# Slot schedule of the x hi/lo splits on ScalarE and VectorE in the attention phase

A Trainium2 kernel in raw Bass, reviewed for correctness before it was run.

## The reference

~~~python
import numpy as np
import jax
import jax.numpy as jnp
def _softmax(x, axis=-1):
    return jax.nn.softmax(x, axis=axis)
def _gelu(x):
    return jax.nn.gelu(x, approximate=True)
def _silu(x):
    return jax.nn.silu(x)
def _sigmoid(x):
    return jax.nn.sigmoid(x)
def _layernorm(x, axis=-1, eps=1e-05):
    m = jnp.mean(x, axis=axis, keepdims=True)
    v = jnp.var(x, axis=axis, keepdims=True)
    return (x - m) / jnp.sqrt(v + eps)
def _scatter_add(tgt, idx, src, axis=0):
    return tgt.at[idx].add(src)
def _segment_sum(src, seg, n):
    return jax.ops.segment_sum(src, seg, n)
kernel_name = 'mk_xattn_seq_d1_seqx_r2_80a393'
def setup_inputs(seed: int=0):
    np.random.seed(seed)
    _w = jnp.asarray
    def _rec_inputs():
        import jax
        import jax.numpy as jnp
        _rk = jax.random.key(seed)
        x = -0.0002928 + 1 * jax.random.normal(jax.random.fold_in(_rk, 1), (16, 512, 512), jnp.float32)
        _lenS = 512 - jax.random.randint(jax.random.fold_in(_rk, 7), (16,), 0, max(1, 512 // 4) + 1, jnp.int32)
        _lenS2 = 512 - jax.random.randint(jax.random.fold_in(_rk, 8), (16,), 0, max(1, 512 // 4) + 1, jnp.int32)
        _ctx_1024P = jax.random.normal(jax.random.fold_in(_rk, 11), (16, 16, 512), jnp.float32)
        _ctx_1024c = jax.random.dirichlet(jax.random.fold_in(_rk, 511), 0.3 * jnp.ones((16,), jnp.float32), (16, 512))
        _ctx_1024t = jnp.einsum('bsk,bkd->bsd', _ctx_1024c, _ctx_1024P)
        _ctx_1024t = _ctx_1024t * jax.lax.rsqrt(jnp.mean(jnp.square(_ctx_1024t)) + 1e-12) * 0.953939
        ctx_1024 = -1.39393e-06 + 0.999914 * (_ctx_1024t + 0.3 * jax.random.normal(jax.random.fold_in(_rk, 611), (16, 512, 512), jnp.float32))
        return (x, ctx_1024)
    x, ctx_1024 = _rec_inputs()
    def _L0_xattn_setup():
        import jax, jax.numpy as jnp
        import numpy as np
        D_MODEL = 512
        N_HEADS = 16
        D_K = D_MODEL // N_HEADS
        D_FF = 2048
        B, S = (2, 1024)
        LN_EPS = 1e-05
        NEG_INF = -1e+30
        def layer_norm(x, g, b):
            mu = jnp.mean(x, axis=-1, keepdims=True)
            var = jnp.mean(jnp.square(x - mu), axis=-1, keepdims=True)
            return (x - mu) * jax.lax.rsqrt(var + LN_EPS) * g + b
        key = jax.random.key(seed)
        ks = jax.random.split(key, 16)
        sd = 0.02
        inp = {'query': jax.random.normal(ks[0], (B, S, D_MODEL), jnp.float32), 'key': jax.random.normal(ks[1], (B, S, D_MODEL), jnp.float32), 'values': jax.random.normal(ks[2], (B, S, D_MODEL), jnp.float32), 'Wq': jax.random.normal(ks[3], (D_MODEL, D_MODEL), jnp.float32) * sd, 'bq': jnp.zeros((D_MODEL,), jnp.float32), 'Wk': jax.random.normal(ks[4], (D_MODEL, D_MODEL), jnp.float32) * sd, 'bk': jnp.zeros((D_MODEL,), jnp.float32), 'Wv': jax.random.normal(ks[5], (D_MODEL, D_MODEL), jnp.float32) * sd, 'bv': jnp.zeros((D_MODEL,), jnp.float32), 'Wo': jax.random.normal(ks[6], (D_MODEL, D_MODEL), jnp.float32) * sd, 'bo': jnp.zeros((D_MODEL,), jnp.float32), 'ln1_g': jnp.ones((D_MODEL,), jnp.float32), 'ln1_b': jnp.zeros((D_MODEL,), jnp.float32), 'W1': jax.random.normal(ks[7], (D_MODEL, D_FF), jnp.float32) * sd, 'b1': jnp.zeros((D_FF,), jnp.float32), 'W2': jax.random.normal(ks[8], (D_FF, D_MODEL), jnp.float32) * sd, 'b2': jnp.zeros((D_MODEL,), jnp.float32), 'ln2_g': jnp.ones((D_MODEL,), jnp.float32), 'ln2_b': jnp.zeros((D_MODEL,), jnp.float32), 'mask': 0}
        return inp
    _L0_xattn_all = _L0_xattn_setup()
    _L0_xattn_in = {k: v for k, v in _L0_xattn_all.items() if k in ('Wq', 'bq', 'Wk', 'bk', 'Wv', 'bv', 'Wo', 'bo', 'ln1_g', 'ln1_b', 'W1', 'b1', 'W2', 'b2', 'ln2_g', 'ln2_b')}
    del _L0_xattn_all
    return {'x': x, 'ctx_1024': ctx_1024, 'L0_xattn_Wq': _L0_xattn_in['Wq'], 'L0_xattn_bq': _L0_xattn_in['bq'], 'L0_xattn_Wk': _L0_xattn_in['Wk'], 'L0_xattn_bk': _L0_xattn_in['bk'], 'L0_xattn_Wv': _L0_xattn_in['Wv'], 'L0_xattn_bv': _L0_xattn_in['bv'], 'L0_xattn_Wo': _L0_xattn_in['Wo'], 'L0_xattn_bo': _L0_xattn_in['bo'], 'L0_xattn_ln1_g': _L0_xattn_in['ln1_g'], 'L0_xattn_ln1_b': _L0_xattn_in['ln1_b'], 'L0_xattn_W1': _L0_xattn_in['W1'], 'L0_xattn_b1': _L0_xattn_in['b1'], 'L0_xattn_W2': _L0_xattn_in['W2'], 'L0_xattn_b2': _L0_xattn_in['b2'], 'L0_xattn_ln2_g': _L0_xattn_in['ln2_g'], 'L0_xattn_ln2_b': _L0_xattn_in['ln2_b']}
def reference(x, ctx_1024, L0_xattn_Wq, L0_xattn_bq, L0_xattn_Wk, L0_xattn_bk, L0_xattn_Wv, L0_xattn_bv, L0_xattn_Wo, L0_xattn_bo, L0_xattn_ln1_g, L0_xattn_ln1_b, L0_xattn_W1, L0_xattn_b1, L0_xattn_W2, L0_xattn_b2, L0_xattn_ln2_g, L0_xattn_ln2_b):
    import jax
    import jax.numpy as jnp
    def _L0_xattn_ref(query, key, values, Wq, bq, Wk, bk, Wv, bv, Wo, bo, ln1_g, ln1_b, W1, b1, W2, b2, ln2_g, ln2_b, mask):
        import jax, jax.numpy as jnp
        import numpy as np
        D_MODEL = 512
        N_HEADS = 16
        D_K = D_MODEL // N_HEADS
        D_FF = 2048
        B, S = (2, 1024)
        LN_EPS = 1e-05
        NEG_INF = -1e+30
        def layer_norm(x, g, b):
            mu = jnp.mean(x, axis=-1, keepdims=True)
            var = jnp.mean(jnp.square(x - mu), axis=-1, keepdims=True)
            return (x - mu) * jax.lax.rsqrt(var + LN_EPS) * g + b
        b, s, d = query.shape
        q = (query @ Wq + bq).reshape(b, s, N_HEADS, D_K).transpose(0, 2, 1, 3)
        k = (key @ Wk + bk).reshape(b, s, N_HEADS, D_K).transpose(0, 2, 1, 3)
        v = (values @ Wv + bv).reshape(b, s, N_HEADS, D_K).transpose(0, 2, 1, 3)
        scores = jnp.einsum('bhqd,bhkd->bhqk', q, k) / jnp.sqrt(jnp.float32(D_K))
        i = jnp.arange(s)[:, None]
        j = jnp.arange(s)[None, :]
        allowed = j < i + mask
        scores = jnp.where(allowed, scores, NEG_INF)
        attn = jax.nn.softmax(scores, axis=-1)
        if mask == 0:
            attn = attn.at[:, :, 0, :].set(0.0)
        ctx = jnp.einsum('bhqk,bhkd->bhqd', attn, v)
        ctx = ctx.transpose(0, 2, 1, 3).reshape(b, s, d)
        attn_out = ctx @ Wo + bo
        x = layer_norm(query + attn_out, ln1_g, ln1_b)
        ffn = jax.nn.relu(x @ W1 + b1) @ W2 + b2
        out = layer_norm(x + ffn, ln2_g, ln2_b)
        return out
    x = _L0_xattn_ref(x, ctx_1024, ctx_1024, L0_xattn_Wq, L0_xattn_bq, L0_xattn_Wk, L0_xattn_bk, L0_xattn_Wv, L0_xattn_bv, L0_xattn_Wo, L0_xattn_bo, L0_xattn_ln1_g, L0_xattn_ln1_b, L0_xattn_W1, L0_xattn_b1, L0_xattn_W2, L0_xattn_b2, L0_xattn_ln2_g, L0_xattn_ln2_b, 0)
    return x
_drawn_inputs = setup_inputs
def setup_inputs(seed=0):
    import zlib
    import numpy as np
    out = dict(_drawn_inputs(seed))
    spreads = {'L0_xattn_bq': (0.0, 0.8),
     'L0_xattn_bk': (0.0, 0.8),
     'L0_xattn_bv': (0.0, 0.1),
     'L0_xattn_bo': (0.0, 0.1),
     'L0_xattn_ln1_g': (1.0, 0.2),
     'L0_xattn_ln1_b': (0.0, 0.1),
     'L0_xattn_b1': (0.0, 0.1),
     'L0_xattn_b2': (0.0, 0.1),
     'L0_xattn_ln2_g': (1.0, 0.2),
     'L0_xattn_ln2_b': (0.0, 0.1)}
    factors = {'L0_xattn_Wq': 7.326, 'L0_xattn_Wk': 7.108}
    for name, (base, spread) in spreads.items():
        noise = np.random.default_rng([zlib.crc32(name.encode()), seed]).standard_normal(out[name].shape)
        drawn = base * np.exp(spread * noise) if base else spread * noise
        out[name] = jnp.asarray(drawn.astype(out[name].dtype))
    for name, factor in factors.items():
        out[name] = (out[name] * factor).astype(out[name].dtype)
    return out
~~~

## The kernel before

This version passed the check below.

Parts that the change does not touch are left out, as marked.

~~~python
import numpy as np
import concourse.bass as bass
from concourse import mybir
from contextlib import ExitStack
F32 = mybir.dt.float32
F32R = mybir.dt.float32r
BF16 = mybir.dt.bfloat16
U32 = mybir.dt.uint32
F16 = mybir.dt.float16
ALU = mybir.AluOpType
ACT = mybir.ActivationFunctionType
AX_X = mybir.AxisListType.X
P = 128
HEADS = 16
MASKED = -1e30
LN_EPS = 1e-5
PROB_BITS = 10
NORM_BOUND = 24.0
HALF_TOP = 16384.0
SUM_TOP = 8192.0
BACK = 2
class Item:
    def __init__(self, n):
        self.n, self.parity = n, n % 2
def due(window, slot, slots, items, first, span=1):
    for back in range(BACK + 1):
        k = slot + slots * back - first
        if 0 <= k < span and 0 <= window - back < items:
            yield Item(window - back), k
def after_first(steps):
    return [(item, k) for item, k in steps if item.n]
def wait_for(eng, sem, per, item, c):
    if per * item.n + c > 0:
        eng.wait_ge(sem, per * item.n + c)
def side_by_side(first, second, start, pace):
    at = 0
    for _ in first:
        at += 1
        if at > start and (at - start) % pace == 0:
# ... lines 40 to 42 left out
class Bounds:
    def __init__(self, nc, stack, w1, w2, b1, g1, be1):
        def sb(name, shape, dt=F32):
            return stack.enter_context(nc.sbuf_tensor(name, shape, dt))
        def sem(name):
            return stack.enter_context(nc.semaphore(name))
        self.w1, self.w2 = (w.rearrange("r (c n) -> (r c) n", n=512) for w in (w1, w2))
        self.pairs = w2.shape[0] // (2 * P)
        self.mixed_w2 = nc.dram_tensor("mixed_w2", [P, self.pairs, 7, 256], F32, kind="Internal").ap()
        b1_cols, norm_cols = b1.shape[1], g1.shape[0] // P
        self.small_at = [(b1, slice(0, b1_cols))]
        for n, v in enumerate((g1, be1)):
            at = b1_cols + n * norm_cols
            self.small_at.append((v.rearrange("(p n) -> p n", p=P), slice(at, at + norm_cols)))
        self.b1_part, self.norm_part = slice(0, b1_cols), slice(b1_cols, b1_cols + 2 * norm_cols)
        self.small = sb("scan_small", [P, b1_cols + 2 * norm_cols])
        self.part = sb("scan_part", [P, 1])
        self.top = sb("scan_top", [P, 4])
        self.value = sb("scale_value", [P, 4])
        self.power = sb("scale_power", [P, 4])
        self.scale = sb("scale", [P, 4])
        self.evac = sb("scale_evac", [P, 4])
        self.less = sb("scale_less", [P, 1])
        self.rows = nc.dram_tensor("scan_rows", [P, 4], F32, kind="Internal").ap()
        self.cleared = sem("scan_cleared")
        self.small_loaded = sem("scan_small_loaded")
        self.seen = sem("scan_seen")
        self.mixed = sem("w2_mixed")
        self.mix_stored = sem("w2_mix_stored")
        self.kept = sem("scan_kept")
        self.spread = sem("scan_spread")
        self.gathered = sem("scan_gathered")
        self.step = sem("scale_step")
        self.ready = sem("scales_ready")
    def tiles(self, step):
        w, k = (self.w2, step) if step < self.pairs else (self.w1, step - self.pairs)
        return [w[(2 * k + n) * P:(2 * k + n + 1) * P, :] for n in (1, 0)]
    def column(self, step):
        return 1 if step < self.pairs else 0
def attention(nc, stack, xT, cT, weights, biases, ctx_rows, stored, load_first, load_vectors, bounds):
    B, D, S = xT.shape
    KT = D // P
    GROUPS = HEADS // 4
    HD = D // HEADS
    QT = S // P
    VW = 3 * HD + 2
    SLOTS = 12 * GROUPS
    SCALE = float(HD) ** -0.5
    PROB_BIAS = PROB_BITS * float(np.log(2.0))
    assert D == S == 512 and HD == 32 and B % 2 == 0 and B > BACK
    CTX_LOAD = 14
    CTX_SPLIT = 24
    X_LOAD = 28
    X_SPLIT = 37
    LIN = 32
    OUT = LIN + 4
    MAX_AT = LIN + 25
    ROW_AT = MAX_AT + 11
    ST_AT = ROW_AT + 6
    PV_AT = ST_AT + 3
    UNITS = [("v", 0), ("v", 1), ("k", 0), ("q", 0), ("v", 2), ("k", 1), ("q", 1), ("v", 3),
             ("k", 2), ("q", 2), ("k", 3), ("q", 3)]
    KQ_INDEX = {u: n for n, u in enumerate(u for u in UNITS if u[0] != "v")}
    GROUP_READY = {t: OUT + 4 * UNITS.index(("q", t)) + 1 for t in range(GROUPS)}
    FIRST_LOADS = LIN + 4 * UNITS.index(("v", QT - 1)) + 5 - SLOTS
    VECTOR_LOADS = GROUP_READY[GROUPS - 1] - SLOTS + 1
    SCAN_LOAD = 42
    SCAN_LOOK = SLOTS + 2
    MIX = SLOTS - 2
    MIX_STORE = SLOTS + 11
    SCANS = 2
    MAX_UNITS = [(0, (0, 1, 2, 3)), (1, (0, 1)), (1, (2, 3)), (2, (0,)), (2, (1,)), (2, (2,)), (2, (3,)),
                 (3, (0,)), (3, (1,)), (3, (2,)), (3, (3,))]
    NMAX = len(MAX_UNITS)
    ST_UNITS = [((0, 0),), ((1, 0), (3, 3 * P)), ((2, 0),)]
    ST_WIDTH = [4 * P, 4 * P, 2 * P]
    FIRST = ("v", "c", "k", "q")
    FIRST_SPLITS = {at: [(w, j) for j in range(KT)] for w, at in (("k", LIN + 1), ("q", LIN + 5))}
    FIRST_TURN = [("v", j // 2) if j % 2 == 0 else ("c", j // 2) for j in range(2 * KT)]
    SHARED_MOVES = 2
    NCHUNK = 2 * KT
    CONSTS = 5 + 3 + 3 + 2
    RAW = KT
    PROBS = 4
    def sem(name):
        return stack.enter_context(nc.semaphore(name))
    with ExitStack() as held:
        def sb(name, shape, dt):
            return held.enter_context(nc.sbuf_tensor(name, shape, dt))
        with ExitStack() as place:
            place.enter_context(nc.sbuf_tensor("first_at", [P, 4, KT, S], F32))
            first = place.enter_context(nc.sbuf_tensor("first", [P, len(FIRST), KT, S], F32))
        acts = {"c": sb("ctxT", [P, 2, KT, S], F32R), "x": sb("xT", [P, 2, KT, S], F32R)}
        stage = sb("stage", [P, 2, 2, 2, S], F32R)
        probs = sb("probs", [P, PROBS, S], F32)
        prob_hi = sb("prob_hi", [P, 4, S], F16)
        prob_lo = sb("prob_lo", [P, 4, S], F16)
        W = {w: sb(f"w{w}", [P, 2, KT, D], F32R) for w in "vkq"}
        raw = sb("raw", [P, RAW, D], F32)
        V = sb("V", [P, 2, QT, HEADS, VW], BF16)
        vf = sb("vf", [P, D], F32)
        heads = sb("heads", [P, GROUPS, 2, 4, S], F32R)
        maxima = sb("maxima", [P, 2, QT, 4], F32)
        negmax_parts = sb("negmax_parts", [P, 2, 4, QT], F32)
        rows = sb("rows", [P, 2, 32], F32)
        osum = sb("osum", [P, QT, HD], F32)
        onorm = sb("onorm", [P, 2, QT, 4, HD], F32)
        bias = {"k": sb("bk", [P, GROUPS], F32), "q": sb("bq", [P, GROUPS], F32)}
        identb = sb("identb", [P, P], BF16)
        mask_q = sb("mask_q", [P, S], BF16)
        mask_q0 = sb("mask_q0", [P, P], BF16)
        mask_k = sb("mask_k", [P, 2, P], BF16)
        mask_k0 = sb("mask_k0", [P, 1, P], BF16)
        lin_ps = held.enter_context(nc.psum_tensor("lin_ps", [P, 2, 512], F32))
        max_ps = held.enter_context(nc.psum_tensor("max_ps", [P, 2, 512], F32))
        st_ps = held.enter_context(nc.psum_tensor("st_ps", [P, 2, 512], F32))
        o_ps = held.enter_context(nc.psum_tensor("o_ps", [P, 2, 512], F32))
    consts = sem("consts")
    const_loaded = sem("const_loaded")
    first_rows = sem("first_rows")
    first_loaded = [sem(f"first_loaded{i}") for i in range(KT * len(FIRST))]
    raw_loaded = [sem(f"raw_loaded{i}") for i in range(RAW)]
    hi_done = sem("hi_done")
    lo_done = sem("lo_done")
    lin_step = sem("lin_step")
    kq_hi = sem("kq_hi")
    lin_out = sem("lin_out")
    v_hi = sem("v_hi")
    v_mid = sem("v_mid")
    v_lo = sem("v_lo")
    heads_loaded = [sem(f"heads_loaded{t}") for t in range(GROUPS)]
    max_done = sem("max_done")
    max_passed = sem("max_passed")
    max_read = sem("max_read")
    neg_step = sem("neg_step")
    rows_ready = sem("rows_ready")
    rows_loaded = [sem(f"rows_loaded{i}") for i in range(2)]
    st_done = sem("st_done")
    exp_done = sem("exp_done")
    pl_done = sem("pl_done")
    pv_done = sem("pv_done")
    o_step = sem("o_step")
    o_out = sem("o_out")
    def chunk_of(kind, j):
        return {"c": 3 * KT, "x": 4 * KT}[kind] + j
    firsts = {"v": W["v"], "c": acts["c"], "k": W["k"], "q": W["q"]}
    def first_tile(kind):
        return FIRST.index(kind)
    def first_split(chunks, split_chunk):
        for kind, j in chunks:
            g = first_tile(kind)
            n = FIRST_TURN.index((kind, j)) if kind in "vc" else g * KT + j
            split_chunk(n, first_loaded[g * KT + j], first[:, g, j, :], firsts[kind][:, :, j, :])
    def heads_moves(t):
        for part in range(3):
            for i in range(4):
                four = stage[32 * i:32 * i + 32, t % 2, :, :, :].rearrange("p a b n -> p (a b) n")
                pick = (four[:, 0:3:2, :], four[:, 1:3, :], four[:, 0:4:3, :])[part]
                yield heads[32 * part:32 * part + 32, t, :, i, :].bitcast(F32), pick.bitcast(F32)
    def sync(sp):
        sources = {"v": weights["v"], "c": cT[0], "k": weights["k"], "q": weights["q"]}
        for kind, j in FIRST_TURN + [(k, j) for k in "kq" for j in range(KT)]:
            g = first_tile(kind)
            sp.dma_start(first[:, g, j, :], sources[kind][j * P:(j + 1) * P, :]
                         ).then_inc(first_loaded[g * KT + j], 16)
            if (kind, j) == ("k", KT - 1):
                for w in "kq":
                    sp.dma_start(bias[w][:, :], biases[w]).then_inc(const_loaded, 16)
        for j in range(KT):
            sp.dma_start(raw[:, j, :], xT[0, j * P:(j + 1) * P, :]).then_inc(raw_loaded[j], 16)
        sp.wait_ge(consts, 1)
        sp.dma_start(ctx_rows.rearrange("(b s) d -> b s d", s=S)[:, 0, :],
                     onorm[0:B, 0, :, :, :].rearrange("p q h d -> p (q h d)")).then_inc(first_rows, 16)
        for src, at in bounds.small_at:
            sp.dma_start(bounds.small[:, at], src).then_inc(bounds.small_loaded, 16)
        def source(a, item, j):
            return a[item.n, j * P:(j + 1) * P, :]
        for window in range(B + BACK):
            for s in range(SLOTS):
                for item, _ in due(window, s, SLOTS, B, SCAN_LOAD):
                    for n, src in enumerate(bounds.tiles(item.n)):
                        wait_for(sp, lo_done, NCHUNK, item, chunk_of("x", n) + 1)
                        sp.dma_start(raw[:, n, :], src).then_inc(raw_loaded[n], 16)
                for item, _ in due(window, s, SLOTS, B, MIX_STORE):
                    if item.n < bounds.pairs:
                        blocks = raw[:, :, :].rearrange("p i (h n) -> p (i h) n", n=256)
                        wait_for(sp, bounds.mixed, 5, item, 5)
                        for at, src in ((slice(0, 2), blocks[:, 0:4:3, :]), (slice(2, 4), blocks[:, 1:3, :]),
                                        (slice(4, 7), blocks[:, 4:7, :])):
                            sp.dma_start(bounds.mixed_w2[:, item.n, at, :], src).then_inc(bounds.mix_stored, 16)
                if (window, s) == (B, SCAN_LOOK - SLOTS + 2):
# ... lines 234 to 254 left out
                for j in range(KT):
                    for item, _ in after_first(due(window, s, SLOTS, B, CTX_LOAD + j)):
                        src = source(cT, item, j)
                        wait_for(sp, lo_done, NCHUNK, item, chunk_of("x", j) + 1 - NCHUNK)
# ... lines 259 to 262 left out
                        sp.dma_start(raw[:, j, :], src).then_inc(raw_loaded[j], 16)
                    for item, _ in after_first(due(window, s, SLOTS, B, X_LOAD + 2 * j)):
                        src = source(xT, item, j)
                        wait_for(sp, lo_done, NCHUNK, item, chunk_of("c", j) + 1)
# ... lines 267 to 329 left out
                            wait_for(pool, bounds.mixed, 5, item, 3)
                        pool.tensor_tensor(block[:, out, :], block[:, in0, :], block[:, in1, :], op
                                           ).then_inc(bounds.mixed, 1)
                yield
    def scalar(act):
        def split(item, kind, j):
            wait_for(act, raw_loaded[j], 48 if j < SCANS else 32, item, 16 if kind == "x" else 0)
            act.activation(acts[kind][:, 0, j, :], raw[:, j, :], ACT.Copy).then_inc(hi_done, 1)
        def split_first(n, loaded, src, parts):
            act.wait_ge(loaded, 16)
            act.activation(parts[:, 0, :], src, ACT.Copy).then_inc(hi_done, 1)
        first_split(FIRST_TURN, split_first)
        for window in range(B + BACK):
            for s in range(SLOTS):
                if window == 0:
                    first_split(FIRST_SPLITS.get(s, []), split_first)
                for n, (kind, t) in enumerate(UNITS):
                    if kind == "v":
                        for item, _ in due(window, s, SLOTS, B, OUT + 4 * n):
                            wait_for(act, lin_step, SLOTS, item, 4 * n + 4)
                            wait_for(act, pv_done, SLOTS, item, 1 - SLOTS)
                            act.activation(V[:, item.parity, t, :, HD:2 * HD],
                                           lin_ps[:, n % 2, :].rearrange("p (h d) -> p h d", d=HD), ACT.Copy
                                           ).then_inc(v_hi, 1)
                        for item, _ in due(window, s, SLOTS, B, OUT + 4 * n + 1):
                            wait_for(act, lin_out, len(UNITS), item, n + 1)
                            act.activation(V[:, item.parity, t, :, 2 * HD:3 * HD],
                                           vf[:, :].rearrange("p (h d) -> p h d", d=HD), ACT.Copy
                                           ).then_inc(v_mid, 1)
                    else:
                        for item, _ in due(window, s, SLOTS, B, OUT + 4 * n):
                            wait_for(act, lin_step, SLOTS, item, 4 * n + 4)
                            wait_for(act, heads_loaded[(t - 2) % GROUPS], 192, item, 192 if t > 1 else 0)
                            if item.n == 0 and (kind, t) == ("k", 0):
                                act.wait_ge(const_loaded, 32)
                            act.activation(stage[:, t % 2, "qk".index(kind), 0, :], lin_ps[:, n % 2, :],
                                           ACT.Identity, bias=bias[kind][:, t:t + 1]).then_inc(kq_hi, 1)
                for t in range(SHARED_MOVES):
                    if s + SLOTS * window == GROUP_READY[t]:
                        act.wait_ge(lin_out, UNITS.index(("q", t)) + 1)
                        for n, (dst, src) in enumerate(heads_moves(t)):
                            if n % 2:
                                act.dma_start(dst, src).then_inc(heads_loaded[t], 16)
                for j in range(KT):
                    for item, _ in after_first(due(window, s, SLOTS, B, CTX_SPLIT + 2 * j)):
                        wait_for(act, lin_step, SLOTS, item, 4 * UNITS.index(("k", 3)) + j + 1 - SLOTS)
                        split(item, "c", j)
                    for item, _ in due(window, s, SLOTS, B, X_SPLIT + 2 * j):
                        wait_for(act, lin_step, SLOTS, item, 4 * UNITS.index(("q", 3)) + j + 1 - SLOTS)
                        split(item, "x", j)
                for item, k in due(window, s, SLOTS, B, ST_AT, SLOTS):
                    w = ST_WIDTH[k % 3]
                    wait_for(act, st_done, SLOTS, item, k + 1)
                    wait_for(act, pl_done, SLOTS, item, k + 1 - PROBS)
                    wait_for(act, pv_done, SLOTS, item, k + 1 - 4)
                    act.activation(probs[:, k % PROBS, 0:w], st_ps[:, k % 2, 0:w], ACT.Exp, bias=PROB_BIAS,
                                   scale=SCALE)
                    act.activation(prob_hi[:, k % 4, 0:w], st_ps[:, k % 2, 0:w], ACT.Exp, bias=PROB_BIAS,
                                   scale=SCALE
                                   ).then_inc(exp_done, 1)
                yield
    def vector(dve):
        def split(item, kind, j):
            wait_for(dve, hi_done, NCHUNK, item, chunk_of(kind, j) + 1)
            dve.tensor_tensor(acts[kind][:, 1, j, :], raw[:, j, :], acts[kind][:, 0, j, :], ALU.subtract
                              ).then_inc(lo_done, 1)
        def split_first(n, loaded, src, parts):
            dve.wait_ge(hi_done, n + 1)
            dve.tensor_tensor(parts[:, 1, :], src, parts[:, 0, :], ALU.subtract).then_inc(lo_done, 1)
        first_split(FIRST_TURN, split_first)
        dve.memset(bounds.top[:, 0:SCANS], 0.0).then_inc(bounds.cleared, 1)
        def scales(dve):
            w1, w2, b1, norm = (bounds.top[:, n:n + 1] for n in range(4))
            value, power, scale, evac = bounds.value, bounds.power, bounds.scale, bounds.evac
            dve.wait_ge(bounds.kept, B + 1)
            dve.tensor_scalar(value[:, 0:2], bounds.top[:, 0:2], 1e-12, None, ALU.max).then_inc(bounds.step, 1)
            dve.tensor_scalar(value[:, 2:3], norm, NORM_BOUND, 1e-12, ALU.mult, ALU.max).then_inc(bounds.step, 1)
            dve.tensor_scalar(evac[:, 0:1], norm, 2.0 * D, None, ALU.mult).then_inc(bounds.step, 1)
            dve.wait_ge(bounds.step, 3)
            dve.scalar_tensor_tensor(out=value[:, 3:4], in0=w1, scalar=evac[:, 0:1], in1=b1,
                                     op0=ALU.mult, op1=ALU.add).then_inc(bounds.step, 1)
            dve.wait_ge(bounds.step, 4)
            dve.tensor_scalar(value[:, 3:4], value[:, 3:4], 1e-12, None, ALU.max).then_inc(bounds.step, 1)
            dve.wait_ge(bounds.step, 5)
            dve.tensor_scalar(power[:, :].bitcast(U32), value[:, :].bitcast(U32), 0x7F800000, None, ALU.bitwise_and
                              ).then_inc(bounds.step, 1)
            dve.wait_ge(bounds.step, 6)
            dve.reciprocal(scale[:, :], power[:, :]).then_inc(bounds.step, 1)
            dve.wait_ge(bounds.step, 7)
            dve.tensor_scalar(scale[:, 0:4:2], scale[:, 0:4:2], HALF_TOP, None, ALU.mult).then_inc(bounds.step, 1)
            dve.tensor_scalar(scale[:, 1:4:2], scale[:, 1:4:2], SUM_TOP, None, ALU.mult).then_inc(bounds.step, 1)
            dve.wait_ge(bounds.step, 9)
            dve.tensor_tensor(evac[:, 0:1], scale[:, 0:1], scale[:, 2:3], ALU.mult).then_inc(bounds.step, 1)
            dve.tensor_tensor(evac[:, 1:2], scale[:, 1:2], scale[:, 3:4], ALU.mult).then_inc(bounds.step, 1)
            dve.wait_ge(bounds.step, 11)
# ... lines 425 to 428 left out
        for window in range(B + BACK):
            for s in range(SLOTS):
# ... lines 431 to 443 left out
                    wait_for(dve, bounds.seen, SCANS, item, SCANS + 2)
                    if item.n == 0:
                        dve.wait_ge(bounds.cleared, 1)
                    top = bounds.top[:, bounds.column(item.n):bounds.column(item.n) + 1]
                    dve.tensor_tensor(top, top, bounds.part[:, :], ALU.max).then_inc(bounds.kept, 1)
                if (window, s) == (B, SCAN_LOOK - SLOTS + 10):
                    dve.wait_ge(bounds.gathered, 16)
                    dve.tensor_reduce(bounds.top[:, :], raw[:, 0, :].rearrange("p (r c) -> p c r", c=4), AX_X, ALU.max
                                      ).then_inc(bounds.kept, 1)
                    scales(dve)
                for h in range(HEADS):
                    t, i = h // 4, h % 4
                    o = o_ps[:, h % 2, 0:QT * VW].rearrange("p (q w) -> p q w", w=VW)
                    for item, _ in due(window, s, SLOTS, B, PV_AT + 3 * h + 3):
                        wait_for(dve, pv_done, SLOTS, item, 3 * h + 3)
                        wait_for(dve, o_out, HEADS, item, h)
                        dve.tensor_reduce(osum[:, :, :],
                                          o[:, :, 0:3 * HD].rearrange("p q (c d) -> p q d c", c=3),
                                          AX_X, ALU.add).then_inc(o_step, 1)
                        dve.reciprocal(o[:, :, 3 * HD], o[:, :, 3 * HD]).then_inc(o_step, 1)
                    for item, _ in due(window, s, SLOTS, B, PV_AT + 3 * h + 4):
                        wait_for(dve, o_step, 2 * HEADS, item, 2 * h + 2)
                        if i == 0:
                            wait_for(dve, stored[t % 2], 64, item, 32 * (t // 2))
                            if t == 0 and item.n == 0:
                                dve.wait_ge(first_rows, 16)
                        dve.tensor_tensor(onorm[:, t % 2, :, i, :], osum[:, :, :],
                                          o[:, :, 3 * HD].unsqueeze(2).to_broadcast([P, QT, HD]), ALU.mult
                                          ).then_inc(o_out, 1)
                for t in range(GROUPS):
                    for item, _ in due(window, s, SLOTS, B, ROW_AT + 12 * t):
                        wait_for(dve, max_read, NMAX * GROUPS, item, NMAX * (t + 1))
                        wait_for(dve, rows_ready, GROUPS, item, t)
                        by_head = maxima[:, t % 2, :, :].rearrange("p q h -> p h q")
                        hi, lo = negmax_parts[:, 0, :, :], negmax_parts[:, 1, :, :]
                        dve.tensor_scalar(hi.bitcast(F32R), by_head, -1.0, None, ALU.mult).then_inc(neg_step, 1)
                        wait_for(dve, neg_step, 2 * GROUPS, item, 2 * t + 1)
                        dve.scalar_tensor_tensor(out=lo.bitcast(F32R), in0=by_head, scalar=-1.0, in1=hi,
                                                 op0=ALU.mult, op1=ALU.subtract).then_inc(neg_step, 1)
                        wait_for(dve, neg_step, 2 * GROUPS, item, 2 * t + 2)
                        wait_for(dve, rows_loaded[t % 2], 128, item, 64 * (t // 2))
                        dve.transpose(rows[:, t % 2, :].bitcast(U32),
                                      negmax_parts[:, :, :, :].rearrange("p c h q -> p (c h q)").bitcast(U32)
                                      ).then_inc(rows_ready, 1)
                for j in range(KT):
                    for item, _ in after_first(due(window, s, SLOTS, B, CTX_SPLIT + 2 * j + 2)):
                        split(item, "c", j)
                    for item, _ in due(window, s, SLOTS, B, X_SPLIT + 2 * j + 2):
                        split(item, "x", j)
                for n, (kind, t) in enumerate(UNITS):
                    if kind == "v":
                        vr = vf[:, :].rearrange("p (h d) -> p h d", d=HD)
                        for item, _ in due(window, s, SLOTS, B, OUT + 4 * n):
                            wait_for(dve, v_hi, QT, item, t + 1)
                            wait_for(dve, v_lo, QT, item, t)
                            dve.tensor_tensor(vr, lin_ps[:, n % 2, :].rearrange("p (h d) -> p h d", d=HD),
                                              V[:, item.parity, t, :, HD:2 * HD], ALU.subtract
                                              ).then_inc(lin_out, 1)
                        for item, _ in due(window, s, SLOTS, B, OUT + 4 * n + 2):
                            wait_for(dve, v_mid, QT, item, t + 1)
                            dve.tensor_tensor(V[:, item.parity, t, :, 0:HD], vr,
                                              V[:, item.parity, t, :, 2 * HD:3 * HD], ALU.subtract
                                              ).then_inc(v_lo, 1)
                    else:
                        qk = "qk".index(kind)
                        for item, _ in due(window, s, SLOTS, B, OUT + 4 * n):
                            wait_for(dve, kq_hi, len(KQ_INDEX), item, KQ_INDEX[kind, t] + 1)
                            if item.n == 0 and (kind, t) == ("k", 0):
                                dve.wait_ge(const_loaded, 32)
                            dve.scalar_tensor_tensor(out=stage[:, t % 2, qk, 1, :], in0=lin_ps[:, n % 2, :],
                                                     scalar=bias[kind][:, t:t + 1], in1=stage[:, t % 2, qk, 0, :],
                                                     op0=ALU.add, op1=ALU.subtract).then_inc(lin_out, 1)
                for t in range(GROUPS):
                    for item, k in due(window, s, SLOTS, B, MAX_AT + 12 * t, 12):
                        if k < NMAX:
                            q, hs = MAX_UNITS[k]
                            n = NMAX * t + k
                            if k == 0:
                                wait_for(dve, rows_ready, GROUPS, item, t - 1)
                            wait_for(dve, max_done, NMAX * GROUPS, item, n + 1)
                            w = P * (q + 1)
                            scores = max_ps[:, (MAX_AT + 12 * t + k) % 2, 0:len(hs) * w]
                            scores = scores.rearrange("p (h n) -> p h n", n=w)
                            mask = mask_q[:, S - w:S] if q else mask_q0[:, :]
                            dve.sem_inc(max_passed, 1)
                            for a, h in enumerate(hs):
                                last = dve.tensor_tensor_reduce(
                                    out=scores[:, a, :], in0=scores[:, a, :], in1=mask, scale=1.0,
                                    scalar=MASKED, op0=ALU.add, op1=ALU.max, accum_out=maxima[:, t % 2, q, h:h + 1])
                            last.then_inc(max_read, 1)
                yield
    def tensor(pe):
        def scores_for_max(item, t, k):
            q, hs = MAX_UNITS[k]
            bank = (MAX_AT + 12 * t + k) % 2
# ... lines 539 to 550 left out
        def linear(window, s):
            for n, (kind, t) in enumerate(UNITS):
                a = acts["x" if kind == "q" else "c"]
                for item, j in due(window, s, SLOTS, B, LIN + 4 * n, 4):
                    first = item.n == 0
                    if n == 0 and first:
                        pe.wait_ge(lo_done, FIRST_TURN.index(("c", j)) + 1)
                    elif n in (0, UNITS.index(("q", 0))):
                        wait_for(pe, lo_done, NCHUNK, item, chunk_of("cx"[n > 0], j) + 1)
                    elif first and (kind, t) == ("k", 0) and j == 0:
                        pe.wait_ge(lo_done, 3 * KT)
                    if j == 0:
# ... lines 563 to 647 left out
    programs.o_read = (o_out, HEADS * B)
    return programs
class Programs:
    def __init__(self, sync, gpsimd, scalar, vector, tensor):
        self.sync, self.gpsimd, self.scalar, self.vector, self.tensor = sync, gpsimd, scalar, vector, tensor
FRONT_VECTORS = ("bo", "g1", "be1")
BACK_VECTORS = ("b2", "g2", "be2")
class Early:
    def __init__(self, nc, stack, d):
        self.FIRST, self.RAW, self.U = 4, 6, 2
        with ExitStack() as place:
            def sb(name, shape, dt=F32):
                return place.enter_context(nc.sbuf_tensor(name, shape, dt))
# ... lines 661 to 666 left out
        self.stored = [stack.enter_context(nc.semaphore(f"stored{i}")) for i in range(2)]
        self.raw_loaded = [stack.enter_context(nc.semaphore(f"w_loaded{i}")) for i in range(self.RAW)]
        self.o_loaded = [stack.enter_context(nc.semaphore(f"o_loaded{u}")) for u in range(self.U)]
        self.x_loaded = stack.enter_context(nc.semaphore("x_loaded"))
        self.columns_loaded = stack.enter_context(nc.semaphore("columns_loaded"))
        self.front_loaded = stack.enter_context(nc.semaphore("front_loaded"))
        self.back_loaded = stack.enter_context(nc.semaphore("back_loaded"))
# ... lines 674 to 682 left out
    def load_first(self, sp, ctx_rows, x, wo, columns):
        T = self.U * P
# ... lines 685 to 694 left out
def feed(nc, stack, ctx_rows, x, wo, w1, w2, b1c, bvc, early, out, bounds, before):
    N, D = x.shape
    FF = w1.shape[1]
    KT, FT = D // P, FF // P
    U = early.U
    T = U * P
    CHUNKS = N // T
    SLOTS = FT
    assert early.FIRST == KT
    assert D == 512 and FT == 16 and N % T == 0 and CHUNKS % 2 == 0 and CHUNKS > BACK
    LOAD = 0
    ADD_BO = 2
    OTR = 2
    PROJ = 5
    RES = 6
# ... lines 710 to 716 left out
    STORE = RES2 + 9
    W1Q = FF // 512
    RAW = early.RAW
    PAIRS = FT // 2
    PRODUCTS = 7
    HALVES = ((0, 1, 2, 3), (4, 5, 6))
    HS = 4
    HF = 3
    def sem(name):
        return stack.enter_context(nc.semaphore(name))
# ... lines 727 to 729 left out
    x1_rows = nc.dram_tensor("x1_rows", [T, D], F32, kind="Internal").ap()
    with ExitStack() as held:
        def sb(name, shape, dt=F32):
            return held.enter_context(nc.sbuf_tensor(name, shape, dt))
# ... lines 734 to 759 left out
        front = held.enter_context(nc.psum_tensor("front", [P, 2, 512], F32))
        h_ps = held.enter_context(nc.psum_tensor("h_ps", [P, 2, 512], F32))
        acc = held.enter_context(nc.psum_tensor("acc", [P, 4, 512], F32))
# ... lines 763 to 807 left out
    def w1_chunks(f):
        return KT + order.index(("w1", 4 * (f // (FT // W1Q)) + KT - 1)) + 1
    def w2_chunks(p):
        return KT + order.index(("w2", (PRODUCTS * (p + 1) - 1) // 2)) + 1
    def heads_group(n):
        last = 2 * n + 1
        end = 13824 + 7168 * (last // PRODUCTS) + 512 * (PRODUCTS + last % PRODUCTS + 1)
        return min((end - 1) // 16384, 4)
    def split_slot(n):
        return n if n < KT else PROJ + (n - KT) * 2 // 3
    def raw_slot(n):
        k = n % RAW
        return raw[:, k, :] if k < early.FIRST else more_raw[:, k - early.FIRST, :]
    def part_of(n, part):
        if n >= KT and order[n - KT][0] == "w2":
            return chunks[n][1][part]
        return chunks[n][1][:, part, :]
    def raw_of(n):
        if n >= KT and order[n - KT][0] == "w2":
            return raw_slot(n).rearrange("p (h n) -> p h n", h=2)
        return raw_slot(n)
    def weights_due(window, slot, behind=0):
        if window <= BACK:
            return [n for n in range(len(chunks)) if split_slot(n) + behind == slot + SLOTS * window]
        return []
    LNS = 2 * U + 4
    scale_w1, scale_w2, scale_x1, scale_h = (bounds.scale[:, n:n + 1] for n in range(4))
# ... lines 835 to 837 left out
    BV_AT = PROJ - 1
    bv_parts = turned[:, 1, :, :, 0:P]
    def sync(sp):
        def token_rows(a, item):
            return a[item.n * T:(item.n + 1) * T, :]
        for window in range(CHUNKS + BACK):
            for s in range(SLOTS):
                for item, _ in after_first(due(window, s, SLOTS, CHUNKS, LOAD)):
                    src_o, src_x = token_rows(ctx_rows, item), token_rows(x, item)
                    wait_for(sp, x1_turned, U, item, 0)
# ... lines 848 to 875 left out
    def gpsimd(pool):
        for window in range(CHUNKS + BACK):
            for s in range(SLOTS):
                for u in range(U):
                    if (window, s) == (0, BV_AT + 2 + u):
                        pool.wait_ge(x_loaded, 16)
                        pool.wait_ge(bo_step, 3)
                        pool.tensor_tensor(x_in[:, u, :], x_in[:, u, :], (vec["bo"] if u else bo_row0)[:, :], ALU.add
                                           ).then_inc(bo_added, 1)
                    for item, _ in after_first(due(window, s, SLOTS, CHUNKS, ADD_BO + u)):
                        wait_for(pool, x_loaded, 16, item, 16)
                        added = vec["bo"] if u or item.parity else bo_row0
# ... lines 888 to 1108 left out
    def tensor(pe):
        for window in range(CHUNKS + BACK):
            for s in range(SLOTS):
# ... lines 1112 to 1164 left out
                yield
    return Programs(sync, gpsimd, scalar, vector, tensor)
INPUTS = ["xT", "cT", "x", "Wq", "Wk", "Wv", "Wo", "W1", "W2", "bq", "bk", "bv", "b1",
          "bo", "g1", "be1", "b2", "g2", "be2"]
FEED_AFTER = 38
FEED_PACE = 2
def build(nc, a, out):
    tokens, d = a["x"].shape
    ctx_rows = nc.dram_tensor("ctx_rows", [tokens, d], F32, kind="Internal").ap()
    vectors = {v: a[v] for v in FRONT_VECTORS + BACK_VECTORS}
    with ExitStack() as stack:
        bounds = Bounds(nc, stack, a["W1"], a["W2"], a["b1"], a["g1"], a["be1"])
        b1c = stack.enter_context(nc.sbuf_tensor("b1c", list(a["b1"].shape), F32))
        bvc = stack.enter_context(nc.sbuf_tensor("bvc", list(a["bv"].shape), F32))
# ... lines 1179 to 1200 left out
def kernel(**inputs):
    import concourse.bacc as bacc
    from concourse.bass_utils import run_bass_kernel_spmd
    def given(name):
        return np.asarray(inputs[name])
    def columns(v):
        return v.reshape(-1, P).T
    x, ctx = given("x"), given("ctx_1024")
    b, s, d = x.shape
# ... lines 1210 to 1217 left out
    for name in INPUTS:
        arrays["in_" + name] = np.ascontiguousarray(layout[name])
        args[name] = nc.dram_tensor("in_" + name, arrays["in_" + name].shape, F32, kind="ExternalInput").ap()
    out = nc.dram_tensor("out", [b * s, d], F32, kind="ExternalOutput").ap()
    build(nc, args, out)
    result = run_bass_kernel_spmd(nc, [arrays], core_ids=[0])
    return result.results[0]["out"].reshape(b, s, d)
~~~

## The change

The change splits each batch's `x` chunks into their hi and lo parts four slots sooner, so that the query projection finds its operands ready with more margin. The first batch keeps its old place, because its splits must follow the start-up splits of the q weights. A helper, `x_splits`, returns the items due for a slot and serves both ScalarE (hi) and VectorE (lo, two slots behind).

~~~diff
--- before.py
+++ after.py
@@ -92,9 +92,10 @@
     assert D == S == 512 and HD == 32 and B % 2 == 0 and B > BACK
     CTX_LOAD = 14
     CTX_SPLIT = 24
     X_LOAD = 28
-    X_SPLIT = 37
+    X_SPLIT = 33
+    FIRST_X_SPLIT = 37
     LIN = 32
     OUT = LIN + 4
     MAX_AT = LIN + 25
     ROW_AT = MAX_AT + 11
@@ -182,8 +183,12 @@
     pl_done = sem("pl_done")
     pv_done = sem("pv_done")
     o_step = sem("o_step")
     o_out = sem("o_out")
+    def x_splits(window, slot, j, behind=0):
+        rest = after_first(due(window, slot, SLOTS, B, X_SPLIT + 2 * j + behind))
+        first = due(window, slot, SLOTS, 1, FIRST_X_SPLIT + 2 * j + behind)
+        return [item for item, _ in (*rest, *first)]
     def chunk_of(kind, j):
         return {"c": 3 * KT, "x": 4 * KT}[kind] + j
     firsts = {"v": W["v"], "c": acts["c"], "k": W["k"], "q": W["q"]}
     def first_tile(kind):
@@ -373,9 +378,9 @@
                 for j in range(KT):
                     for item, _ in after_first(due(window, s, SLOTS, B, CTX_SPLIT + 2 * j)):
                         wait_for(act, lin_step, SLOTS, item, 4 * UNITS.index(("k", 3)) + j + 1 - SLOTS)
                         split(item, "c", j)
-                    for item, _ in due(window, s, SLOTS, B, X_SPLIT + 2 * j):
+                    for item in x_splits(window, s, j):
                         wait_for(act, lin_step, SLOTS, item, 4 * UNITS.index(("q", 3)) + j + 1 - SLOTS)
                         split(item, "x", j)
                 for item, k in due(window, s, SLOTS, B, ST_AT, SLOTS):
                     w = ST_WIDTH[k % 3]
@@ -487,9 +492,9 @@
                                       ).then_inc(rows_ready, 1)
                 for j in range(KT):
                     for item, _ in after_first(due(window, s, SLOTS, B, CTX_SPLIT + 2 * j + 2)):
                         split(item, "c", j)
-                    for item, _ in due(window, s, SLOTS, B, X_SPLIT + 2 * j + 2):
+                    for item in x_splits(window, s, j, 2):
                         split(item, "x", j)
                 for n, (kind, t) in enumerate(UNITS):
                     if kind == "v":
                         vr = vf[:, :].rearrange("p (h d) -> p h d", d=HD)
~~~

## The check

The check is the build for the chip, then a run in the instruction-level simulator with its race detector on. The run must end, and the outputs must be finite and agree with the reference within bounds. The ways it can end:

A. it passes
B. a data race: two accesses to the same memory (SBUF, PSUM or DRAM) that nothing orders, a PSUM bank conflict among them
C. a semaphore race: a wait that different increments can meet, or an increment or clear that is not ordered with a wait and can change what the wait sees
D. deadlock or hang: instructions wait on each other for ever, whether the build finds the cycle, the simulator stops, or the run times out
E. NaN or inf turns up in an output or on the way
F. wrong values: finite, but they differ from the reference by more than the check allows
G. a read of memory that was never written or still holds another tile's data, or an access out of bounds
H. the build refuses the kernel: no space, an operand or instruction that the hardware rules do not allow, or a check of the builder such as low-precision accumulation
I. the chip stops the program with an error

## The review, before the run

The change moves instructions within two in-order streams and alters no wait value or increment. The risks are therefore count order, reuse of `raw` and `acts["x"]`, new wait cycles, and orderings that held only through the old position.

**Which items are emitted.** `rest` drops item 0. `first` uses `due(..., 1, FIRST_X_SPLIT + ...)`, which yields only item 0, in window 0. Each item and chunk thus gets one ScalarE split and one VectorE split. The last first-item slot is 37+6+2 = 45, below 48, so nothing spills into another window. The local name `first` hides the tile only inside the helper.

**Order of `hi_done` and `lo_done`.** Both are counted by position: 8n+13+j for c and 8n+17+j for x.
- For n ≥ 1, ScalarE issues c at 24, 26, 28, 30 and x at 33, 35, 37, 39.
- VectorE issues c at 26..32 and x at 35..41. c still precedes x on both engines, and the next window's c comes later.
- In window 0 the k weights split at 33 and the q weights at 37, and x0 follows at 37. On ScalarE `first_split(FIRST_SPLITS.get(s, []))` comes earlier in the slot body. Starting item 0 at 33 would have broken the count, and `FIRST_X_SPLIT = 37` prevents that.

**`acts["x"]` is single-buffered.** The last reader of chunk j of item n-1 is unit q3, step j, at slot 32+44+j = 76+j, which is slot 28+j of window n. ScalarE still waits for `lin_step` ≥ 48n+44+j+1-48 = 48(n-1)+45+j, exactly that step. VectorE writes the lo part after `hi_done`, so it inherits this order. VectorE's older read of the hi part precedes PE's use through `lo_done`.

**`raw[:, j, :]`.** The x load is issued at 28+2j after `lo_done` for c chunk j. ScalarE waits on `raw_loaded[j]` at 48n+16, or 32n+16 for j ≥ 2. These totals are unchanged: one x load per item and one c load per item after the first, plus a scan load per item for j < 2. A slow DMA now stalls ScalarE at 33+2j but cannot give stale data. The scan load at 42 still waits for `lo_done` of x0 and x1. VectorE's x3 now ends at 41, ahead of the pool mixing at 46.

**Deadlock.** The ScalarE step at 33+2j needs SP at 28+2j and PE at 28+j. VectorE at 35+2j needs ScalarE at 33+2j. PE's q0 at 44+j needs VectorE at 35+2j, at most 41. Every edge still points to a later slot. A new cycle through the ScalarE split's waits on SP or PE would need SP, by 28+2j, or PE, by 28+j, to depend on ScalarE or VectorE work at or after the moved split. SP's dependencies nearby run the right way: q3's heads move at slot 33 needs `lin_out` from slot 32, and x3's load at 34 follows it.

**Orderings lent by position.** The waits on `lin_step` and `raw_loaded` that move earlier only strengthen ScalarE. The increments now release earlier, so a waiter on `lo_done` learns less about other VectorE work. The visible consumers name their own semaphores: `v_hi`, `v_mid`, `kq_hi`, `max_done`, `o_step`, `rows_ready`. PE's reuse of `lin_ps` and `max_ps`, and the pool's mixing waits, are not shown. Reuse of q0's bank could not have rested on the old x0 increment, since VectorE's v1 read is at slot 40 and that increment was at 39.

**PSUM.** The moved instructions touch SBUF only, so they add no bank access.

**Memory overlays.** `first` overlays stage and the probability tiles, not `acts` or `raw`. Item 0, the only item in flight with those start-up tiles, is unmoved. The early feed loads begin in window B, after the last x split in window B-1.

**Numerics, shapes and build.** Operands, dtypes and arithmetic are identical, and no memory is added. Nothing is read before it is written.

The place deserving least trust is the hidden SP code around slots 28 to 34, where a wait looking five to eight slots ahead would now close a cycle. Nothing visible does that.

Chances: A 93%, B 2%, C 1%, D 2%, E 0.3%, F 1%, G 0.3%, H 0.3%, I 0.1%.

Forecast: A

## The result

The version passed the check.

## An earlier try

An earlier version of this change failed with a data race:

~~~text
RaceCondition: Single-core race (core 0)
READ(wq) without proper synchronization with prior op WRITE(wq) which is Activation instruction #19, but this READ is only synchronized with Activation instructions through #18.
Prior Instruction I-6707 : ACT Activation wait:S[first_loaded15]>=16 out=[dt.float32r@wq_set+1536:[[4096, 128], [1, 512]]] in=[dt.float32@first_set+7680:[[8192, 128], [1, 512]], 0, 1, 0] func=ActivationFunctionType.Copy  update:S[hi_done]++1
Current Instruction I-14583 : DVE TensorTensor wait:S[hi_done]>=16 out=[dt.float32r@wq_set+3584:[[4096, 128], [1, 512]]] in=[dt.float32@first_set+7680:[[8192, 128], [1, 512]], dt.float32r@wq_set+1536:[[4096, 128], [1, 512]]] op=AluOpType.subtract  update:S[lo_done]++1
~~~

From that version to this one:

~~~diff
--- before.py
+++ after.py
@@ -88,18 +88,19 @@
     VW = 3 * HD + 2
     SLOTS = 12 * GROUPS
     SCALE = float(HD) ** -0.5
     PROB_BIAS = PROB_BITS * float(np.log(2.0))
     assert D == S == 512 and HD == 32 and B % 2 == 0 and B > BACK
     CTX_LOAD = 14
     CTX_SPLIT = 24
     X_LOAD = 28
     X_SPLIT = 33
+    FIRST_X_SPLIT = 37
     LIN = 32
     OUT = LIN + 4
     MAX_AT = LIN + 25
     ROW_AT = MAX_AT + 11
     ST_AT = ROW_AT + 6
     PV_AT = ST_AT + 3
     UNITS = [("v", 0), ("v", 1), ("k", 0), ("q", 0), ("v", 2), ("k", 1), ("q", 1), ("v", 3),
              ("k", 2), ("q", 2), ("k", 3), ("q", 3)]
     KQ_INDEX = {u: n for n, u in enumerate(u for u in UNITS if u[0] != "v")}
@@ -177,18 +178,22 @@
     neg_step = sem("neg_step")
     rows_ready = sem("rows_ready")
     rows_loaded = [sem(f"rows_loaded{i}") for i in range(2)]
     st_done = sem("st_done")
     exp_done = sem("exp_done")
     pl_done = sem("pl_done")
     pv_done = sem("pv_done")
     o_step = sem("o_step")
     o_out = sem("o_out")
+    def x_splits(window, slot, j, behind=0):
+        rest = after_first(due(window, slot, SLOTS, B, X_SPLIT + 2 * j + behind))
+        first = due(window, slot, SLOTS, 1, FIRST_X_SPLIT + 2 * j + behind)
+        return [item for item, _ in (*rest, *first)]
     def chunk_of(kind, j):
         return {"c": 3 * KT, "x": 4 * KT}[kind] + j
     firsts = {"v": W["v"], "c": acts["c"], "k": W["k"], "q": W["q"]}
     def first_tile(kind):
         return FIRST.index(kind)
     def first_split(chunks, split_chunk):
         for kind, j in chunks:
             g = first_tile(kind)
             n = FIRST_TURN.index((kind, j)) if kind in "vc" else g * KT + j
@@ -368,19 +373,19 @@
                     if s + SLOTS * window == GROUP_READY[t]:
                         act.wait_ge(lin_out, UNITS.index(("q", t)) + 1)
                         for n, (dst, src) in enumerate(heads_moves(t)):
                             if n % 2:
                                 act.dma_start(dst, src).then_inc(heads_loaded[t], 16)
                 for j in range(KT):
                     for item, _ in after_first(due(window, s, SLOTS, B, CTX_SPLIT + 2 * j)):
                         wait_for(act, lin_step, SLOTS, item, 4 * UNITS.index(("k", 3)) + j + 1 - SLOTS)
                         split(item, "c", j)
-                    for item, _ in due(window, s, SLOTS, B, X_SPLIT + 2 * j):
+                    for item in x_splits(window, s, j):
                         wait_for(act, lin_step, SLOTS, item, 4 * UNITS.index(("q", 3)) + j + 1 - SLOTS)
                         split(item, "x", j)
                 for item, k in due(window, s, SLOTS, B, ST_AT, SLOTS):
                     w = ST_WIDTH[k % 3]
                     wait_for(act, st_done, SLOTS, item, k + 1)
                     wait_for(act, pl_done, SLOTS, item, k + 1 - PROBS)
                     wait_for(act, pv_done, SLOTS, item, k + 1 - 4)
                     act.activation(probs[:, k % PROBS, 0:w], st_ps[:, k % 2, 0:w], ACT.Exp, bias=PROB_BIAS,
                                    scale=SCALE)
@@ -482,19 +487,19 @@
                                                  op0=ALU.mult, op1=ALU.subtract).then_inc(neg_step, 1)
                         wait_for(dve, neg_step, 2 * GROUPS, item, 2 * t + 2)
                         wait_for(dve, rows_loaded[t % 2], 128, item, 64 * (t // 2))
                         dve.transpose(rows[:, t % 2, :].bitcast(U32),
                                       negmax_parts[:, :, :, :].rearrange("p c h q -> p (c h q)").bitcast(U32)
                                       ).then_inc(rows_ready, 1)
                 for j in range(KT):
                     for item, _ in after_first(due(window, s, SLOTS, B, CTX_SPLIT + 2 * j + 2)):
                         split(item, "c", j)
-                    for item, _ in due(window, s, SLOTS, B, X_SPLIT + 2 * j + 2):
+                    for item in x_splits(window, s, j, 2):
                         split(item, "x", j)
                 for n, (kind, t) in enumerate(UNITS):
                     if kind == "v":
                         vr = vf[:, :].rearrange("p (h d) -> p h d", d=HD)
                         for item, _ in due(window, s, SLOTS, B, OUT + 4 * n):
                             wait_for(dve, v_hi, QT, item, t + 1)
                             wait_for(dve, v_lo, QT, item, t)
                             dve.tensor_tensor(vr, lin_ps[:, n % 2, :].rearrange("p (h d) -> p h d", d=HD),
                                               V[:, item.parity, t, :, HD:2 * HD], ALU.subtract
~~~

## Which parts matter

Each of these was run through the same check:

- the change without its part at lines 377 to 377 (from `for item, _ in due(window, s, SLOTS, B, X_SPLIT + 2 * j):`) of the kernel before: failed with a data race ("RaceCondition: Single-core race (core 0) / READ(wq) without proper synchronization with prior op WRITE(wq) which is Activation instruction #16, but this READ is only synchronized with Activation instructions through #15. / Prior Instruction I-6701 : ACT Activation wait:S[first_loaded12]>=16 out=[dt.float32r@wq_set:[[4096, 128], [1, 512]]] in=[dt.float32@first_set+6144:[[8192, 128], [1, 512]], 0, 1, 0] func=ActivationFunctionType.Copy  update:S[hi_done]++1")

## Why

**What decides it: the order of increments on `hi_done`.** ScalarE raises this semaphore once per split, and VectorE waits on it by position. A start-up split waits with `dve.wait_ge(hi_done, n + 1)`, so q chunk j (n = 12+j) waits for 13+j. An x split waits for `chunk_of(kind, j) + 1`, which for item 0 is 17+j. These numbers are right only if ScalarE's 13th to 16th increments are the q weights and its 17th to 20th are x0.

In the passing version that order holds. `FIRST_TURN` gives increments 1–8. Slot 33 gives 9–12 (k). At slot 37 the start-up loop stands earlier in the slot body than the x loop, so q takes 13–16 and x0 starts at 17. `FIRST_X_SPLIT = 37` keeps item 0 at its old slot.

**The slip was run.** The earlier try had `X_SPLIT = 33` for every item. The Activations on ScalarE then count out as follows:
- 1–8 are `FIRST_TURN`.
- 9–12 are k and 13 is x chunk 0, at slot 33.
- 14 is x chunk 1, at slot 35.
- 15 is the `V` hi copy of `("v", 0)`, at slot 36. It raises `v_hi`, not `hi_done`.
- 16–19 are q, at slot 37.

q chunk 3 is therefore Activation #19 but the 18th `hi_done` increment. Its reader waits for 16, which q chunk 1 already meets. VectorE's earlier x chunk 0 split, at slot 35, waited for 17. That is q chunk 2, Activation #18, and so the report says "only synchronized with Activation instructions through #18". q chunks 0 to 2 were covered only by this accident.

**The run with a part left out agrees.** With ScalarE on the plain `due(...)` line and VectorE on `x_splits`, ScalarE's order is the faulty one again, while VectorE no longer splits x before q. The wait for 13 is met by x chunk 0. VectorE's `v_hi` wait at slot 36 carries it to Activation #15. q chunk 0 is #16, and that is the read the tool refuses. In both failing runs the fault is thus ScalarE's order; the shared helper mends it there and keeps VectorE two slots behind.

**Items after the first.** They have no start-up splits. ScalarE issues c at 24–30 and x at 33–39; VectorE issues c at 26–32 and x at 35–41. Each item adds eight increments in the order `chunk_of` expects, so moving x four slots earlier cannot cross c.

**Reuse of `acts["x"]`.** The wait `4 * UNITS.index(("q", 3)) + j + 1 - SLOTS` comes to 48(n-1)+45+j. That is q3's step j of the item before, which PE reaches at slot 28+j of window n. The split at 33+2j stands after it, so the wait orders the overwrite and points backwards in the schedule.

**Reuse of `raw`.** The x load stands at slot 28+2j, behind `lo_done` for the c chunk, and the split waits on `raw_loaded[j]`. The scan load at slot 42 waits for `lo_done` of the x chunk by count. None of these values changed.

**What is not settled.** The VectorE half left out by itself was not run, nor was any `X_SPLIT` other than 33 and 37. PE's waits on `lin_ps`, most of the pool code and some SP slots are not printed, so for those only the pass speaks. VectorE's calls for the k and q start-up splits are not printed either; that its q splits come at slot 37, ahead of that slot's x split, is inferred from `FIRST_SPLITS` and the two reports. No timing is shown.

## On a chip

No chip run is shown, so whether the query projection starts sooner is open. In the code the x load now leads its split by five slots instead of nine, and a late DMA would hold ScalarE at `raw_loaded[j]` rather than give stale data. That the hi/lo split through float32r behaves on the chip as in the simulator rests on nothing shown.

## The review in hindsight

The forecast was right, and the deciding step was the count order: "Starting item 0 at 33 would have broken the count, and `FIRST_X_SPLIT = 37` prevents that." The earlier try and the run with the ScalarE part left out both fail at exactly that place. The review got there from the order of statements inside ScalarE's slot 37 and from the formulas for `hi_done`.

It could have carried the count one step further and said what the slip would look like: a wait met by the wrong increment, hence a read of `W["q"]` that may come before its hi part is written. The numbers 13+j and 17+j were at hand.

One claim has weaker footing than its wording suggests. "The early feed loads begin in window B" is given without a line, and the code that issues those loads is left out. The result does not contradict it.

## What to carry to other kernels

When one semaphore counts many producers and consumers wait by position, moving a producer past another one in its stream changes what the values between them mean, even if every wait and the total stay the same. Write out the increments in issue order for the moved code, above all in the first trip, where start-up work shares the counter. Then check each consumer's wait against that list: the run with only VectorE's half of the exception in place still raced, because the producers' order on ScalarE was the faulty one. A read that passes may be covered by another wait, as q chunks 0 to 2 were in the earlier try.
